# A change to a kernel

A Trainium2 kernel in raw Bass. Each change is traced through the code before it is run; then its result is given, and at the end why.

## The inputs

From the reference program:

~~~python
kernel_name = 'mk_conv_preact_d4_conv_nchw128_921e75'
~~~

The reference program's inputs, by name, type and shape:

~~~text
x: float32 [4, 128, 128, 128]
L0_conv_ln_w: float32 [128]
L0_conv_ln_b: float32 [128]
L0_conv_W_in: float32 [512, 128]
L0_conv_conv_w: float32 [256, 4]
L0_conv_conv_b: float32 [256]
L0_conv_W_xproj: float32 [40, 256]
L0_conv_W_dt: float32 [256, 8]
L0_conv_b_dt: float32 [256]
L0_conv_A_log: float32 [256, 16]
L0_conv_D: float32 [256]
L0_conv_W_out: float32 [128, 256]
L1_conv_w_kg: float32 [36, 32, 3, 3]
L1_conv_b_kg: float32 [36]
L1_conv_w_pw: float32 [128, 32, 1, 1]
L1_conv_b_pw: float32 [128]
L2_conv_weight: float32 [8, 128, 128, 3, 3]
L2_conv_bias_e: float32 [8, 128]
L2_conv_fc_w: float32 [8, 128]
L2_conv_fc_b: float32 [8]
L2_conv_se_w1: float32 [16, 128]
L2_conv_se_w2: float32 [128, 16]
L3_conv_weight: float32 [128, 128, 3, 3]
L3_conv_conv_bias: float32 [128]
L3_conv_bias: float32 [1]
~~~

## The kernel

This version passes the check below. Parts that the changes do not touch are left out, as marked.

~~~python
from contextlib import ExitStack
import numpy as np
import concourse.bass as bass
from concourse import mybir
from concourse.bass import ds
F32 = mybir.dt.float32
F32R = mybir.dt.float32r
ALU = mybir.AluOpType
ACT = mybir.ActivationFunctionType
BATCH, C, H, W = 4, 128, 128, 128
ROWS = 4
T = ROWS * W
TILES = H // ROWS
HALVES = 2
DS = 16
TAPS = 9
MODES = 16
RING = 2
DEEP = 4
LEAD = 3
BC_BANKS = 3
PADW = W + 2
LN_EXP = "natural_log_exp_and_others"
EXP_TANH = "exp_and_others"
# ... lines 25 to 64 left out
def build(nc, io, out):
    ctx = ExitStack()
    with ctx:
        def sb(name, shape, dt=F32):
            return ctx.enter_context(nc.sbuf_tensor(name, shape, dt))
        def sem(name):
            return ctx.enter_context(nc.semaphore(name))
# ... lines 72 to 98 left out
        ARENA = 27660
        arena = sb("arena", [C, ARENA])
        at = [0]
        def take(n, k=None):
            a = arena[:, at[0]:at[0] + n]
            at[0] += n
            assert at[0] <= ARENA
            return a
        def halves(n=T):
            return take(HALVES * n).rearrange("p (h t) -> p h t", h=HALVES)
# ... lines 109 to 111 left out
        u, zs, delta = ([halves() for _ in range(2)] for _ in range(3))
        hst = [halves() for _ in range(RING)]
        dA, dBu, prod = ([halves() for _ in range(DEEP)] for _ in range(3))
        b_sb = [take(T) for _ in range(RING)]
        at[0] = 0
        w2 = take(TAPS * C).rearrange("p (k o) -> p k o", k=TAPS)
        w3 = take(TAPS * C).rearrange("p (k o) -> p k o", k=TAPS)
        se_w1, se_w2 = take(C), take(C)
        tab_a = take(TILES * 32)
        tab_b = take(T)
        fw, fh, rot = take(32), take(64), take(4 * 512)
        win = [take(6 * PADW).rearrange("p (r w) -> p r w", r=6) for _ in range(2)]
        sum_pool, sum_dve = take(T), take(T)
        gated = [take(T) for _ in range(2)]
        over = take(4608)
        prods = over.rearrange("p (k t) -> p k t", k=TAPS)
        row_t = [over[:, T * k:T * (k + 1)] for k in range(2)]
        g_norm = [over[:, T * (k + 2):T * (k + 3)] for k in range(2)]
        over = take(4608)
        dft_w = over[:, 0:4096].rearrange("p (h f) -> p h f", h=H)
        x_tap = over.rearrange("p (k f) -> p k f", k=TAPS)
        dft_wt = take(4096).rearrange("p (f c) -> p f c", f=32)
        rot_tmp = gated[0]
        o_t = take(T).rearrange("p (j k) -> p j k", j=4)
        ta = [take(32) for _ in range(2)]
        low = [take(C) for _ in range(2)]
        out_buf = [sum_pool, sum_dve]
        bank = [ctx.enter_context(nc.psum_tensor(f"bank{k}", [C, T], F32)) for k in range(8)]
        work0, work1 = bank[0], bank[1]
        b_ps, c_ps, y_ps = bank[2:4], bank[4:6], bank[6:8]
        names = """weights_in tables_in late_in prep_pool prep_dve prep_pe prep_act
            stats_done mv_ready gmean_ps gmean_ready gvar_ready gvar_ps glog_ready grstd_ready gn_ready
            g_ready cen_ready sq_ready var_ready lnv_ready rs_ready xn_ready xin_ready xin_evac hist_done
            z_ready z_evac zs_ready tap_done thu_ready u_ready xdbl_ready dts_ready hh_ready l_ready
            dt_ready v_done abs_done exp_done sp_ready delta_ready du_ready
            bbc_ready bs_ready dbu_ready da_ready scan_ready st_saved cbc_ready prod_ready prod_used
            yd_ready yz_ready proj_ready x0_upd
            win1 kern_ready kh_ready kl_ready bc_ready prod1_ready addp_done sump_ready addd_done
            sumd_ready pw_ready x1_upd
            avg_ready se1_ps se1_ready se2_ps seexp_ready seadd_ready se_ready seb_ready
            win2 conv2_ready gated_ready x2_upd
            g3_ready rowt_ps rowt_ready dftw_ps dftw_ready dftt_ps dftt_ready spec_ps
            xt_ready rot1_done rot2_done o_ps o_ready ta_ready low_ps low_ready
            win3 conv3_ready out_ready pads_done""".split()
        S = {n: sem(n) for n in names}
        x_in = [sem(f"x_in{k}") for k in range(8)]
        stored = [sem(f"stored{p}") for p in range(2)]
        def px(i, rows=ROWS, up=0):
            return xres[:, ds(W * (1 - up) + T * i, rows * W)]
        def pairs(eng, tile):
            tile(0, 0, 0, 2)
            tile(1, 1, 1, 2)
            with eng.Fori(1, TILES // 2 - 1) as k:
                tile(2 * k, 0, 2, 2)
                tile(2 * k + 1, 1, 2, 2)
            tile(TILES - 2, 0, 2, 1)
            tile(TILES - 1, 1, 2, 0)
        loads = [
            (square[:, :], io["t_square"]), (w_in[:, :], io["w_in"]),
            (w_x[:, :, 0:8], io["w_x"][:, :, 0:8]), (w_x[:, :, 32:64], io["w_x"][:, :, 8:40]),
            (w_x[:, :, 64:96], io["w_x"][:, :, 8:40]), (w_dt[0:8, :, :], io["w_dt"]),
            (w_out[:, :, :], io["w_out"]), (a_neg[:, :, :], io["a_log"]),
            (conv_w[:, :, :], io["conv_w"]), (ln_w, io["ln_w"]), (ln_b, io["ln_b"]),
            (conv_b, io["conv_b"]), (dt_b, io["b_dt"]), (d_skip, io["d"]),
            (b_kg[0:36, :], io["b_kg"]), (b_kg[64:100, :], io["b_kg"]), (b_pw, io["b_pw"]),
            (b_e, io["b_e"]), (b_l3, io["b_l3"]), (b_one, io["b_one"].partition_broadcast(C)),
            (arena[:, 0:TAPS * C], io["t_tap_sel"]), (arena[:, 2048:2048 + 2 * DS], io["t_state_sel"]),
        ]
        for g in range(4):
            lo = 32 * g
            for first in (0, 64):
                loads.append((w_kg[lo:lo + 32, :, first + TAPS * g:first + TAPS * (g + 1)], io["w_kg"][g]))
            loads.append((w_pw[lo:lo + 32, lo:lo + 32], io["w_pw"][g]))
        loaded = 16 * len(loads)
        block = ctx.enter_context(nc.Block())
        @block.sync
        def _(sp):
            for name in ("bs_ready", "st_saved", "prod_ready", "dbu_ready"):
                sp.sem_inc(S[name], RING)
            for name in ("scan_ready", "prod_used"):
                sp.sem_inc(S[name], DEEP)
            sp.sem_inc(S["prod1_ready"], BC_BANKS)
            for p in range(2):
                sp.sem_inc(stored[p], 16)
            sp.wait_ge(S["prep_pool"], 5)
            for dst, src in loads:
                sp.dma_start(dst, src).then_inc(S["weights_in"], 16)
            with sp.Fori(0, BATCH) as b:
                for p in range(2):
                    sp.wait_ge(stored[p], 16 * (TILES // 2) * b + 16)
                for k in range(8):
                    sp.dma_start(xres[:, W + 2048 * k:W + 2048 * (k + 1)],
                                 io["x"][ds(b, 1), :, 2048 * k:2048 * (k + 1)].rearrange("b c t -> (b c) t")
                                 ).then_inc(x_in[k], 16)
                sp.wait_ge(S["x0_upd"], TILES * (b + 1))
                for dst, src in ((w2, io["w2"]), (w3, io["w3"]), (se_w1, io["se_w1"]), (se_w2, io["se_w2"]),
                                 (tab_a, io["t_ta"]), (tab_b, io["t_tb"]), (fw, io["t_fw"]), (fh, io["t_fh"]),
                                 (rot, io["t_rot"].partition_broadcast(C))):
                    sp.dma_start(dst, src).then_inc(S["late_in"], 16)
                def store(i, p, seen, left):
                    sp.wait_ge(S["out_ready"], TILES * b + i + 1)
                    sp.dma_start(out[ds(b, 1), :, ds(T * i, T)].rearrange("b c t -> (b c) t"),
                                 out_buf[p]).then_inc(stored[p], 16)
                pairs(sp, store)
            for p in range(2):
                sp.wait_ge(stored[p], 16 * (TILES // 2) * BATCH + 16)
        @block.tensor
        def _(pe):
            def mm(dst, lhs, rhs, start=True, stop=True):
                return pe.matmul(dst, lhs, rhs, start=start, stop=stop)
# ... lines 222 to 226 left out
            with pe.Fori(0, BATCH) as b:
                def group_norm(layer):
                    s = 4 * b + layer + 1
                    pe.wait_ge(S["mv_ready"], s)
                    mm(work0[:, 0:1], groupmat, mv[:, 0:1]).then_inc(S["gmean_ps"], 1)
                    pe.wait_ge(S["gvar_ready"], s)
                    mm(work1[:, 0:1], groupmat, gvar).then_inc(S["gvar_ps"], 1)
                group_norm(0)
                def front(t, step, first=False):
                    if step == 11:
                        pe.wait_ge(S["g_ready"], t + 1)
                        if not first:
                            pe.wait_ge(S["v_done"], 2 * t)
                        mm(work1[:, :], center, g_tile).then_inc(S["cen_ready"], 1)
                    if step == 13:
                        pe.wait_ge(S["sq_ready"], t + 1)
                        mm(work0[:, :], meanmat, sq).then_inc(S["var_ready"], 1)
                def back(t, r, step, seen=0):
# ... lines 245 to 254 left out
                    if step == 7:
# ... lines 256 to 258 left out
                        pe.wait_ge(S["u_ready"], t + 1)
                        mm(work0[:, :], w_x[:, 0, :], u[r][:, 0, :], stop=False)
                        mm(work0[:, :], w_x[:, 1, :], u[r][:, 1, :], start=False).then_inc(S["xdbl_ready"], 1)
                    if step == 9:
                        pe.wait_ge(S["z_evac"], 2 * t + 2)
# ... lines 264 to 267 left out
                def post(t, left):
                    if left:
                        pe.wait_ge(S["z_evac"], 2 * t + 5)
                    pe.wait_ge(S["yz_ready"], t + 1)
                    mm(work0[:, :], w_out[:, 0, :], yd[:, 0, :], stop=False)
                    mm(work0[:, :], w_out[:, 1, :], yd[:, 1, :], start=False).then_inc(S["proj_ready"], 1)
                def bcast_b(t, r, n):
                    q = DS * t + n
                    if n == 0:
                        pe.wait_ge(S["l_ready"], t + 1)
                    pe.wait_ge(S["bs_ready"], q + 1)
                    mm(b_ps[n % 2][:, :], state_sel[:, n:n + 1].broadcast_to([C, C]), hl[r][:, :]).then_inc(S["bbc_ready"], 1)
                def bcast_c(t, r, n):
                    q = DS * t + n
                    pe.wait_ge(S["prod_ready"], q + 1)
                    mm(c_ps[n % 2][:, :], state_sel[:, DS + n:DS + n + 1].broadcast_to([C, C]), hl[r][:, :]).then_inc(S["cbc_ready"], 1)
                def sum_y(t, n, wait_y):
                    q = DS * t + n
                    pe.wait_ge(S["prod_ready"], q + 1 + RING)
                    if wait_y:
                        pe.wait_ge(S["yd_ready"], t)
                    for h in range(HALVES):
                        m = mm(y_ps[h][:, :], ident, prod[n % DEEP][:, h, :], start=(n == 0), stop=(n == DS - 1))
                    m.then_inc(S["prod_used"], 1)
# ... lines 292 to 300 left out
                def tile0(i, p, seen, left):
                    t = TILES * b + i
                    for n in range(DS):
# ... lines 304 to 310 left out
                        elif left:
                            bcast_c(t + 1, 1 - p, 0)
                        if seen and n == 0:
                            sum_y(t - 1, DS - 1, False)
                        if n >= 1:
                            sum_y(t, n - 1, n == 1 and seen)
                        if left:
                            back(t + 1, 1 - p, n, seen)
                        if n == 5 and seen:
                            post(t - 1, left)
                        if left == 2:
                            front(t + 2, n)
                pairs(pe, tile0)
                sum_y(t0 + TILES - 1, DS - 1, False)
                pe.wait_ge(S["x0_upd"], t0 + TILES - 1)
                post(t0 + TILES - 1, 0)
                group_norm(1)
                def kern(t, p, k):
                    if k == 0:
                        pe.wait_ge(S["win1"], t + 1)
                    m = mm(bank[2 + p][:, :].rearrange("p (r w) -> p r w", r=ROWS), w_kg[:, k, :],
                           win[p][:, k // 3:k // 3 + ROWS, k % 3:k % 3 + W], start=(k == 0), stop=(k == TAPS - 1))
                    if k == TAPS - 1:
                        m.then_inc(S["kern_ready"], 1)
                def pointwise(t, p):
                    pe.wait_ge(S["sump_ready"], t + 1)
                    mm(bank[p][:, :], w_pw[:, :], sum_pool, stop=False)
                    pe.wait_ge(S["sumd_ready"], t + 1)
                    mm(bank[p][:, :], w_pw[:, :], sum_dve, start=False).then_inc(S["pw_ready"], 1)
                for k in range(TAPS):
                    kern(t0, 0, k)
                def tile1(i, p, seen, left):
                    t = TILES * b + i
                    for k in range(TAPS):
                        if k == 0:
                            pe.wait_ge(S["kl_ready"], t + 1)
                        pe.wait_ge(S["prod1_ready"], TAPS * t + k + 1)
                        mm(bank[4 + k % BC_BANKS][:, :], tap_sel[:, k, :], hl[p][:, :]).then_inc(S["bc_ready"], 1)
                        if left:
                            kern(t + 1, 1 - p, k)
                        if k == 4 and seen:
                            pointwise(t - 1, 1 - p)
                pairs(pe, tile1)
# ... lines 354 to 359 left out
                mm(work1[:, 0:1], se_w2, se_mid).then_inc(S["se2_ps"], 1)
                def conv(dst, w, p, k, stop):
                    return mm(dst[:, :].rearrange("p (r w) -> p r w", r=ROWS), w[:, k, :],
                              win[p][:, k // 3:k // 3 + ROWS, k % 3:k % 3 + W], start=(k == 0), stop=stop)
                def tile2(i, p, seen, left):
                    t = TILES * b + i
                    pe.wait_ge(S["win2"], t + 1)
                    if seen == 2:
                        pe.wait_ge(S["gated_ready"], t - 1)
                    for k in range(TAPS):
                        m = conv(bank[2 + p], w2, p, k, k == TAPS - 1)
                    m.then_inc(S["conv2_ready"], 1)
                pairs(pe, tile2)
                group_norm(3)
                def spectrum(i, p, seen, left):
                    t = TILES * b + i
                    pe.wait_ge(S["g3_ready"], t + 1)
                    if seen == 2:
                        pe.wait_ge(S["rowt_ready"], t - 1)
                    for r in range(ROWS):
                        m = pe.transpose(bank[2 + p][:, W * r:W * (r + 1)], g_norm[p][:, W * r:W * (r + 1)], ident)
                    m.then_inc(S["rowt_ps"], 1)
                    if seen:
                        dft_rows(t - 1, 1 - p)
                    if not left:
                        dft_rows(t, p)
                def dft_rows(t, p):
                    pe.wait_ge(S["rowt_ready"], t + 1)
                    for r in range(ROWS):
                        m = mm(bank[4 + p][:, 32 * r:32 * (r + 1)], row_t[p][:, W * r:W * (r + 1)], fw)
                    m.then_inc(S["dftw_ps"], 1)
                pairs(pe, spectrum)
                pe.wait_ge(S["dftw_ready"], t0 + TILES)
                for j in range(8):
                    if j >= 2:
                        pe.wait_ge(S["dftt_ready"], 8 * b + j - 1)
                    for f in range(4):
                        m = pe.transpose(bank[2 + j % 2][:, C * f:C * (f + 1)], dft_w[:, :, 4 * j + f], ident)
                    m.then_inc(S["dftt_ps"], 1)
                pe.wait_ge(S["dftt_ready"], 8 * (b + 1))
                for fy in range(MODES):
                    mm(work0[:, 32 * fy:32 * (fy + 1)], dft_wt[:, 2 * fy, :], fh[:, 0:32], stop=False)
                    m = mm(work0[:, 32 * fy:32 * (fy + 1)], dft_wt[:, 2 * fy + 1, :], fh[:, 32:64], start=False)
                m.then_inc(S["spec_ps"], 1)
                for k in range(TAPS):
                    pe.wait_ge(S["xt_ready"], TAPS * b + k + 1)
                    for j in range(4):
                        m = mm(bank[2 + j][:, 0:C], x_tap[:, k, C * j:C * (j + 1)], w3[:, k, :],
                               start=(k == 0), stop=(k == TAPS - 1))
                m.then_inc(S["o_ps"], 1)
                def low_rows(t, p):
                    pe.wait_ge(S["ta_ready"], t + 1)
                    for j in range(4):
                        m = mm(bank[6 + p][32 * j:32 * (j + 1), 0:C], ta[p], o_t[:, j, :])
                    m.then_inc(S["low_ps"], 1)
                pe.wait_ge(S["o_ready"], b + 1)
                low_rows(t0, 0)
                def tile3(i, p, seen, left):
                    t = TILES * b + i
                    pe.wait_ge(S["win3"], t + 1)
                    if seen == 2:
                        pe.wait_ge(S["out_ready"], t - 1)
                    for k in range(TAPS):
                        conv(bank[4 + p], w3, p, k, False)
                    if left:
                        low_rows(t + 1, 1 - p)
                    pe.wait_ge(S["low_ready"], t + 1)
                    mm(bank[4 + p][:, :], low[p], tab_b, start=False).then_inc(S["conv3_ready"], 1)
                pairs(pe, tile3)
        @block.scalar
        def _(act):
            act.preload_act_table_set(LN_EXP)
            act.wait_ge(S["weights_in"], loaded)
            act.activation(a_neg[:, :, :], a_neg[:, :, :], ACT.Exp).then_inc(S["prep_act"], 1)
            with act.Fori(0, BATCH) as b:
                def group_norm(layer):
                    s = 4 * b + layer + 1
                    act.wait_ge(S["gvar_ps"], s)
                    act.activation(glog, work1[:, 0:1], ACT.Ln, bias=eps_gn).then_inc(S["glog_ready"], 1)
                    act.wait_ge(S["glog_ready"], s)
                    act.activation(grstd, glog, ACT.Exp, scale=-0.5).then_inc(S["grstd_ready"], 1)
                act.preload_act_table_set(LN_EXP)
                group_norm(0)
                def front(t, step):
                    if step == 12:
                        act.wait_ge(S["cen_ready"], t + 1)
                        act.activation(sq, work1[:, :], ACT.Square).then_inc(S["sq_ready"], 1)
                    if step == 14:
                        act.wait_ge(S["var_ready"], t + 1)
                        act.activation(rs, work0[:, :], ACT.Ln, bias=eps_gn).then_inc(S["lnv_ready"], 1)
                        act.wait_ge(S["lnv_ready"], t + 1)
                        act.activation(rs, rs, ACT.Exp, scale=-0.5).then_inc(S["rs_ready"], 1)
                def back(t, r, step, seen=0, start=False):
                    if step == 1:
                        if start:
                            prev = zero3.rearrange("p (h t) -> p h t", h=HALVES)
                        else:
                            act.wait_ge(S["tap_done"], 6 * t)
                            prev = xin[:, :, T:T + 3]
                        act.activation(xin[:, :, 0:3], prev, ACT.Copy).then_inc(S["hist_done"], 1)
                        act.wait_ge(S["hist_done"], t + 1)
                        if seen:
# ... lines 462 to 483 left out
                    if step == 8:
                        act.wait_ge(S["xdbl_ready"], t + 1)
                        act.activation(dts, work0[:, :], ACT.Copy).then_inc(S["dts_ready"], 1)
                        act.activation(hl[r][:, :], work0[:, :], ACT.Copy).then_inc(S["hh_ready"], 1)
                    if step == 10:
                        act.wait_ge(S["zs_ready"], t + 1)
# ... lines 490 to 500 left out
                def copy_b(t, n):
                    q = DS * t + n
                    act.wait_ge(S["bbc_ready"], q + 1)
                    act.wait_ge(S["dbu_ready"], q + 1)
                    act.activation(b_sb[n % 2], b_ps[n % 2][:, :], ACT.Copy).then_inc(S["bs_ready"], 1)
                def decay(t, r, n):
                    q = DS * t + n
                    if n == 0:
                        act.wait_ge(S["delta_ready"], t + 1)
                    act.wait_ge(S["scan_ready"], q + 1)
                    for h in range(HALVES):
                        a = act.activation(dA[n % DEEP][:, h, :], delta[r][:, h, :], ACT.Exp,
                                           scale=a_neg[:, h, n:n + 1])
                    a.then_inc(S["da_ready"], 1)
# ... lines 515 to 543 left out
                def head(t, p):
                    act.wait_ge(S["kern_ready"], t + 1)
                    act.activation(hl[p][:, :], bank[2 + p][:, :], ACT.Identity, bias=b_kg).then_inc(S["kh_ready"], 1)
                head(t0, 0)
                def tile1(i, p, seen, left):
                    if left:
                        head(TILES * b + i + 1, 1 - p)
# ... lines 551 to 554 left out
                act.wait_ge(S["se2_ps"], b + 1)
                act.activation(se_exp, work1[:, 0:1], ACT.Exp, scale=-1.0).then_inc(S["seexp_ready"], 1)
                act.wait_ge(S["seb_ready"], b + 1)
                def tile2(i, p, seen, left):
                    t = TILES * b + i
                    act.wait_ge(S["conv2_ready"], t + 1)
                    if seen == 2:
                        act.wait_ge(S["x2_upd"], t - 1)
                    act.activation(gated[p], bank[2 + p][:, :], ACT.Identity, scale=se,
                                   bias=se_b).then_inc(S["gated_ready"], 1)
                pairs(act, tile2)
                group_norm(3)
                def spectrum(i, p, seen, left):
                    t = TILES * b + i
                    act.wait_ge(S["rowt_ps"], t + 1)
                    if seen == 2:
                        act.wait_ge(S["dftw_ps"], t - 1)
                    act.activation(row_t[p], bank[2 + p][:, :], ACT.Copy).then_inc(S["rowt_ready"], 1)
                pairs(act, spectrum)
                for j in range(8):
                    act.wait_ge(S["dftt_ps"], 8 * b + j + 1)
                    act.activation(dft_wt[:, 4 * j:4 * (j + 1), :],
                                   bank[2 + j % 2][:, :].rearrange("p (f c) -> p f c", f=4),
                                   ACT.Copy).then_inc(S["dftt_ready"], 1)
                act.wait_ge(S["o_ps"], b + 1)
                for j in range(4):
                    a = act.activation(o_t[:, j, :], bank[2 + j][:, 0:C], ACT.Copy)
                a.then_inc(S["o_ready"], 1)
                def tile3(i, p, seen, left):
                    t = TILES * b + i
                    act.wait_ge(S["low_ps"], t + 1)
                    if seen == 2:
                        act.wait_ge(S["conv3_ready"], t - 1)
                    act.activation(low[p], bank[6 + p][:, 0:C], ACT.Copy).then_inc(S["low_ready"], 1)
                pairs(act, tile3)
        @block.gpsimd
        def _(pool):
            for m in (w_x[:, :, :], w_dt[:, :, :], w_kg[:, :, :], w_pw[:, :]):
                pool.memset(m, 0.0).then_inc(S["prep_pool"], 1)
            pool.memset(ones[:, :], 1.0)
            pool.memset(cols[:, :], 0.0).then_inc(S["prep_pool"], 1)
            with pool.Fori(0, BATCH) as b:
                def input_gain(t, r, start=False):
                    pool.wait_ge(S["delta_ready"], t + 1)
                    if not start:
                        pool.wait_ge(S["dbu_ready"], DS * t + RING)
                    pool.tensor_tensor(du, delta[r], u[r], ALU.mult).then_inc(S["du_ready"], 1)
                def drive(t, n):
                    q = DS * t + n
                    if n == 0:
                        pool.wait_ge(S["du_ready"], t + 1)
                    pool.wait_ge(S["bs_ready"], q + 1 + RING)
                    pool.wait_ge(S["scan_ready"], q + 1)
                    pool.tensor_tensor(dBu[n % DEEP], du, b_sb[n % 2].unsqueeze(1).broadcast_to([C, HALVES, T]),
                                       ALU.mult).then_inc(S["dbu_ready"], 1)
                def save(t, n):
                    pool.wait_ge(S["scan_ready"], DS * t + n + 1 + DEEP)
                    pool.tensor_tensor(state[:, :, n:n + 1], hst[n % 2][:, :, T - 1:T], ones2,
                                       ALU.mult).then_inc(S["st_saved"], 1)
                def gate(t, r):
                    pool.wait_ge(S["yd_ready"], t + 1)
                    pool.wait_ge(S["zs_ready"], t + 1)
                    pool.tensor_tensor(yd, yd, zs[r], ALU.mult).then_inc(S["yz_ready"], 1)
                t0 = TILES * b
                input_gain(t0, 0, start=True)
                for n in range(LEAD):
                    drive(t0, n)
                def tile0(i, p, seen, left):
                    t = TILES * b + i
                    for n in range(DS):
                        ahead = n + LEAD
                        if left and ahead == DS:
                            input_gain(t + 1, 1 - p)
                        if ahead < DS:
                            drive(t, ahead)
                        elif left:
                            drive(t + 1, ahead - DS)
                        save(t, n)
                        if n == 1 and seen:
                            gate(t - 1, 1 - p)
                pairs(pool, tile0)
                gate(t0 + TILES - 1, 1)
                def tile1(i, p, seen, left):
                    t = TILES * b + i
                    pool.wait_ge(S["prod1_ready"], TAPS * t + 4 + BC_BANKS)
                    pool.tensor_tensor(prods[:, 0:2, :], prods[:, 0:2, :], prods[:, 2:4, :],
                                       ALU.add).then_inc(S["addp_done"], 1)
                    pool.wait_ge(S["addp_done"], t + 1)
                    if seen:
                        pool.wait_ge(S["pw_ready"], t)
                    pool.tensor_tensor(sum_pool, prods[:, 0, :], prods[:, 1, :], ALU.add).then_inc(S["sump_ready"], 1)
                pairs(pool, tile1)
                pool.wait_ge(S["late_in"], 16 * 9 * (b + 1))
                pool.wait_ge(S["o_ready"], b + 1)
                def tile3(i, p, seen, left):
                    t = TILES * b + i
                    if seen == 2:
                        pool.wait_ge(S["low_ps"], t - 1)
                    pool.tensor_tensor(ta[p], tab_a[:, ds(32 * i, 32)], ones[:, 0:1].broadcast_to([C, 32]),
                                       ALU.mult).then_inc(S["ta_ready"], 1)
                pairs(pool, tile3)
        @block.vector
        def _(dve):
            done = S["prep_dve"]
# ... lines 659 to 677 left out
            with dve.Fori(0, BATCH) as b:
                def tile_stats(i):
                    dve.bn_stats(stats[:, ds(i, 1), :].rearrange("p a s -> p (a s)"), px(i)).then_inc(S["stats_done"], 1)
                def group_norm(layer):
                    s = 4 * b + layer + 1
# ... lines 683 to 693 left out
                    dve.wait_ge(S["grstd_ready"], s)
                def normalise(dst, src):
                    return dve.tensor_scalar(dst, src, gmean, grstd, ALU.subtract, ALU.mult)
                def window(i, p, counter):
                    normalise(win[p][:, :, 1:W + 1],
                              px(i, 6, 1).rearrange("p (r w) -> p r w", r=6)).then_inc(S[counter], 1)
                def pad_rows(layer):
                    for r in (0, H + 1):
                        dve.tensor_scalar(xres[:, W * r:W * (r + 1)], ident, 0.0, gmean, ALU.mult,
                                          ALU.add).then_inc(S["pads_done"], 1)
                    dve.wait_ge(S["pads_done"], 6 * b + 2 * layer)
# ... lines 705 to 709 left out
                def taps(t, r, k):
                    for h in range(HALVES):
                        if k < 2:
                            dve.wait_ge(S["tap_done"], 6 * t + 2 * (2 - k) - 1 + h)
                        dve.scalar_tensor_tensor(out=u[r][:, h, :], in0=xin[:, h, k:k + T],
                                                 scalar=conv_w[:, h, k:k + 1], in1=u[r][:, h, :],
                                                 op0=ALU.mult, op1=ALU.add).then_inc(S["tap_done"], 1)
                def front(t, i, step, first=False):
                    if step == 10:
                        if not first:
                            dve.wait_ge(S["u_ready"], t)
                        normalise(g_tile, px(i)).then_inc(S["g_ready"], 1)
                    if step == 15:
                        dve.wait_ge(S["rs_ready"], t + 1)
                        dve.tensor_tensor(xn, work1[:, :], rs, ALU.mult).then_inc(S["xn_ready"], 1)
# ... lines 725 to 744 left out
                def post(t, i, r, step):
# ... lines 746 to 752 left out
                    if step == 6:
                        dve.wait_ge(S["proj_ready"], t + 1)
                        dve.tensor_tensor(px(i), work0[:, :], px(i), ALU.add).then_inc(S["x0_upd"], 1)
                    if step == 8:
                        dve.wait_ge(S["x0_upd"], t + 1)
                        tile_stats(i)
                def scan(t, n, start):
                    q = DS * t + n
                    dve.wait_ge(S["da_ready"], q + 1)
                    dve.wait_ge(S["dbu_ready"], q + 1 + RING)
                    dve.wait_ge(S["st_saved"], q + 1)
                    dve.wait_ge(S["prod_ready"], q + 1)
                    for h in range(HALVES):
                        a = dve.tensor_tensor_scan(hst[n % 2][:, h, :], dA[n % DEEP][:, h, :], dBu[n % DEEP][:, h, :],
                                                   0.0 if start else state[:, h, n:n + 1], ALU.mult, ALU.add)
                    a.then_inc(S["scan_ready"], 1)
                def read_out(t, n):
                    q = DS * t + n
                    dve.wait_ge(S["scan_ready"], q + 1 + DEEP)
                    dve.wait_ge(S["cbc_ready"], q + 1)
                    dve.wait_ge(S["prod_used"], q + 1)
                    dve.tensor_tensor(prod[n % DEEP], hst[n % 2], c_ps[n % 2][:, :].unsqueeze(1).broadcast_to(
                        [C, HALVES, T]), ALU.mult).then_inc(S["prod_ready"], 1)
                t0 = TILES * b
                for step in range(DS):
# ... lines 778 to 782 left out
                def tile0(i, p, seen, left):
                    t = TILES * b + i
                    for n in range(DS):
                        if n + 1 < DS:
                            scan(t, n + 1, not seen)
                        elif left:
                            scan(t + 1, 0, False)
                        read_out(t, n)
                        if left:
# ... lines 792 to 804 left out
                def rest(t, p):
                    dve.wait_ge(S["kh_ready"], t + 1)
                    dve.scalar_tensor_tensor(out=hl[p][64:128, :], in0=bank[2 + p][64:128, :],
                                             scalar=b_kg[64:128, :], in1=hl[p][64:128, :].bitcast(F32),
                                             op0=ALU.add, op1=ALU.subtract).then_inc(S["kl_ready"], 1)
                def update1(t, i, p):
                    dve.wait_ge(S["pw_ready"], t + 1)
                    dve.scalar_tensor_tensor(out=px(i), in0=bank[p][:, :], scalar=b_pw, in1=px(i),
                                             op0=ALU.add, op1=ALU.add).then_inc(S["x1_upd"], 1)
                window(0, 0, "win1")
                rest(t0, 0)
                def tile1(i, p, seen, left):
                    t = TILES * b + i
                    if left:
                        window(i + 1, 1 - p, "win1")
                    for k in range(TAPS):
                        q = TAPS * t + k
                        dve.wait_ge(S["bc_ready"], q + 1)
                        dve.tensor_tensor(prods[:, k, :].rearrange("p (r w) -> p r w", r=ROWS),
                                          bank[4 + k % BC_BANKS][:, :].rearrange("p (r w) -> p r w", r=ROWS),
                                          win[p][:, k // 3:k // 3 + ROWS, k % 3:k % 3 + W],
                                          ALU.mult).then_inc(S["prod1_ready"], 1)
                        if k == 6 and seen:
                            update1(t - 1, i - 1, 1 - p)
                    if seen:
# ... lines 830 to 849 left out
                dve.tensor_scalar(se, se_exp, 1.0, None, ALU.add).then_inc(S["seadd_ready"], 1)
                dve.wait_ge(S["seadd_ready"], b + 1)
                dve.reciprocal(se, se).then_inc(S["se_ready"], 1)
                dve.wait_ge(S["se_ready"], b + 1)
                dve.tensor_tensor(se_b, b_e, se, ALU.mult).then_inc(S["seb_ready"], 1)
                def update2(t, i, p):
                    dve.wait_ge(S["gated_ready"], t + 1)
                    dve.tensor_tensor(px(i), gated[p], px(i), ALU.add).then_inc(S["x2_upd"], 1)
                    dve.wait_ge(S["x2_upd"], t + 1)
                    tile_stats(i)
                window(0, 0, "win2")
                def tile2(i, p, seen, left):
                    t = TILES * b + i
                    if left:
                        if seen:
                            dve.wait_ge(S["conv2_ready"], t)
                        window(i + 1, 1 - p, "win2")
                    if seen:
                        dve.wait_ge(S["win2"], t + (2 if left else 1))
                        update2(t - 1, i - 1, 1 - p)
                pairs(dve, tile2)
                update2(t0 + TILES - 1, TILES - 1, 1)
                group_norm(3)
                pad_rows(3)
                def spectrum(i, p, seen, left):
                    t = TILES * b + i
                    if seen == 2:
                        dve.wait_ge(S["rowt_ps"], t - 1)
                    normalise(g_norm[p], px(i)).then_inc(S["g3_ready"], 1)
                    if seen:
                        keep_rows(t - 1, i - 1, 1 - p)
                    if not left:
                        keep_rows(t, i, p)
                def keep_rows(t, i, p):
                    dve.wait_ge(S["dftw_ps"], t + 1)
                    dve.tensor_copy(dft_w[:, ds(ROWS * i, ROWS), :],
                                    bank[4 + p][:, 0:32 * ROWS].rearrange("p (h f) -> p h f", h=ROWS)
                                    ).then_inc(S["dftw_ready"], 1)
                pairs(dve, spectrum)
                def rotate(dst, src, axis, k):
                    cos, sin = (rot[:, T * (2 * axis + a):T * (2 * axis + a + 1)] for a in range(2))
                    x4, s4, r4 = (v.rearrange("p (y r x) -> p y r x", y=MODES, r=2) for v in (src, sin, rot_tmp))
                    q = (TAPS - 1) * b + k
                    for r in range(2):
                        a = dve.tensor_tensor(r4[:, :, r, :], x4[:, :, 1 - r, :], s4[:, :, r, :], ALU.mult)
                    dve.tensor_tensor(dst, src, cos, ALU.mult).then_inc(S["rot1_done"], 1)
                    dve.wait_ge(S["rot1_done"], q)
                    dve.tensor_tensor(dst, dst, rot_tmp, ALU.add).then_inc(S["xt_ready"], 1)
                dve.wait_ge(S["spec_ps"], b + 1)
                dve.tensor_copy(x_tap[:, 0, :], work0[:, :]).then_inc(S["xt_ready"], 1)
                for k in range(1, TAPS):
                    axis, of = (1, k - 1) if k % 3 else (0, k - 3)
                    dve.wait_ge(S["xt_ready"], TAPS * b + k)
                    rotate(x_tap[:, k, :], x_tap[:, of, :], axis, k)
                window(0, 0, "win3")
                def store_tile(t, i, p):
                    dve.wait_ge(S["conv3_ready"], t + 1)
                    dve.wait_ge(stored[p], 8 * (t - p) + 16)
                    dve.scalar_tensor_tensor(out=out_buf[p], in0=bank[4 + p][:, :], scalar=b_l3, in1=px(i),
                                             op0=ALU.add, op1=ALU.add).then_inc(S["out_ready"], 1)
                def tile3(i, p, seen, left):
                    t = TILES * b + i
                    if left:
                        if seen:
                            dve.wait_ge(S["conv3_ready"], t)
                        window(i + 1, 1 - p, "win3")
                    if seen:
                        store_tile(t - 1, i - 1, 1 - p)
                pairs(dve, tile3)
                store_tile(t0 + TILES - 1, TILES - 1, 1)
_SHAPE = (BATCH, C, H, W)
def kernel(**inputs):
    from concourse import bacc
    from concourse.bass_utils import run_bass_kernel_spmd
    x = {k: np.asarray(v) for k, v in inputs.items()}
    def halves(a):
        return a.reshape(HALVES, C, -1).transpose(1, 0, 2)
    def column(a):
        return a.reshape(-1, 1)
    def taps(a):
        return a.reshape(a.shape[0], a.shape[1], TAPS).transpose(1, 2, 0)
    arrays = {
        "x": x["x"].reshape(BATCH, C, H * W),
        "w_in": x["L0_conv_W_in"].T, "w_x": halves(x["L0_conv_W_xproj"].T),
        "w_dt": x["L0_conv_W_dt"].T.reshape(8, HALVES, C), "w_out": halves(x["L0_conv_W_out"].T),
        "a_log": halves(x["L0_conv_A_log"]), "conv_w": halves(x["L0_conv_conv_w"]),
        "ln_w": column(x["L0_conv_ln_w"]), "ln_b": column(x["L0_conv_ln_b"]),
        "conv_b": x["L0_conv_conv_b"].reshape(HALVES, C).T, "b_dt": x["L0_conv_b_dt"].reshape(HALVES, C).T,
        "d": x["L0_conv_D"].reshape(HALVES, C).T,
        "w_kg": x["L1_conv_w_kg"].reshape(4, TAPS, 32, TAPS).transpose(0, 2, 3, 1),
        "b_kg": column(x["L1_conv_b_kg"]), "w_pw": x["L1_conv_w_pw"].reshape(4, 32, 32).transpose(0, 2, 1),
# ... lines 941 to 943 left out
        "se_w2": np.pad(x["L2_conv_se_w2"].T, ((0, C - 16), (0, 0))),
        "w3": taps(x["L3_conv_weight"]), "b_l3": column(x["L3_conv_conv_bias"]),
        "b_one": x["L3_conv_bias"].reshape(1, 1),
        **{k: v.astype(np.float32) for k, v in shape_tables().items()},
    }
    arrays = {f"in_{k}": np.ascontiguousarray(v) for k, v in arrays.items()}
    nc = bacc.Bacc("TRN2", target_bir_lowering=False, num_devices=1)
    io = {k[3:]: nc.dram_tensor(k, v.shape, F32, kind="ExternalInput").ap() for k, v in arrays.items()}
    out = nc.dram_tensor("out", (BATCH, C, H * W), F32, kind="ExternalOutput").ap()
# ... lines 953 to 956 left out
~~~

## The check

Each version is built for the chip and then run in the instruction-level simulator with its race detector on. The run must end, and the outputs must be finite and agree with the reference within bounds. A version can fail by a data race, a semaphore race, a deadlock, NaN or inf, wrong values, a read of memory that it has not written, or a refusal by the build. The simulator fills memory that was never written with NaN and refuses most reads of bytes that still belong to an earlier tile.

## Change 1, to the kernel above

~~~diff
--- before.py
+++ after.py
@@ -139,6 +139,7 @@
         bank = [ctx.enter_context(nc.psum_tensor(f"bank{k}", [C, T], F32)) for k in range(8)]
         work0, work1 = bank[0], bank[1]
         b_ps, c_ps, y_ps = bank[2:4], bank[4:6], bank[6:8]
+        o_ps = bank[1:4] + bank[6:7]
         names = """weights_in tables_in late_in prep_pool prep_dve prep_pe prep_act
             stats_done mv_ready gmean_ps gmean_ready gvar_ready gvar_ps glog_ready grstd_ready gn_ready
             g_ready cen_ready sq_ready var_ready lnv_ready rs_ready xn_ready xin_ready xin_evac hist_done
@@ -186,7 +187,7 @@
         block = ctx.enter_context(nc.Block())
         @block.sync
         def _(sp):
-            for name in ("bs_ready", "st_saved", "prod_ready", "dbu_ready"):
+            for name in ("bs_ready", "st_saved", "prod_ready", "dbu_ready", "dftw_ready"):
                 sp.sem_inc(S[name], RING)
             for name in ("scan_ready", "prod_used"):
                 sp.sem_inc(S[name], DEEP)
@@ -385,11 +386,12 @@
                         dft_rows(t, p)
                 def dft_rows(t, p):
                     pe.wait_ge(S["rowt_ready"], t + 1)
+                    pe.wait_ge(S["dftw_ready"], t + 1)
                     for r in range(ROWS):
                         m = mm(bank[4 + p][:, 32 * r:32 * (r + 1)], row_t[p][:, W * r:W * (r + 1)], fw)
                     m.then_inc(S["dftw_ps"], 1)
                 pairs(pe, spectrum)
-                pe.wait_ge(S["dftw_ready"], t0 + TILES)
+                pe.wait_ge(S["dftw_ready"], t0 + TILES + RING)
                 for j in range(8):
                     if j >= 2:
                         pe.wait_ge(S["dftt_ready"], 8 * b + j - 1)
@@ -401,10 +403,16 @@
                     mm(work0[:, 32 * fy:32 * (fy + 1)], dft_wt[:, 2 * fy, :], fh[:, 0:32], stop=False)
                     m = mm(work0[:, 32 * fy:32 * (fy + 1)], dft_wt[:, 2 * fy + 1, :], fh[:, 32:64], start=False)
                 m.then_inc(S["spec_ps"], 1)
+                def conv3(t, p):
+                    pe.wait_ge(S["win3"], t + 1)
+                    for k in range(TAPS):
+                        conv(bank[4 + p], w3, p, k, False)
+                conv3(t0, 0)
+                conv3(t0 + 1, 1)
                 for k in range(TAPS):
                     pe.wait_ge(S["xt_ready"], TAPS * b + k + 1)
                     for j in range(4):
-                        m = mm(bank[2 + j][:, 0:C], x_tap[:, k, C * j:C * (j + 1)], w3[:, k, :],
+                        m = mm(o_ps[j][:, 0:C], x_tap[:, k, C * j:C * (j + 1)], w3[:, k, :],
                                start=(k == 0), stop=(k == TAPS - 1))
                 m.then_inc(S["o_ps"], 1)
                 def low_rows(t, p):
@@ -416,11 +424,9 @@
                 low_rows(t0, 0)
                 def tile3(i, p, seen, left):
                     t = TILES * b + i
-                    pe.wait_ge(S["win3"], t + 1)
                     if seen == 2:
                         pe.wait_ge(S["out_ready"], t - 1)
-                    for k in range(TAPS):
-                        conv(bank[4 + p], w3, p, k, False)
+                        conv3(t, p)
                     if left:
                         low_rows(t + 1, 1 - p)
                     pe.wait_ge(S["low_ready"], t + 1)
@@ -578,7 +584,7 @@
                                    ACT.Copy).then_inc(S["dftt_ready"], 1)
                 act.wait_ge(S["o_ps"], b + 1)
                 for j in range(4):
-                    a = act.activation(o_t[:, j, :], bank[2 + j][:, 0:C], ACT.Copy)
+                    a = act.activation(o_t[:, j, :], o_ps[j][:, 0:C], ACT.Copy)
                 a.then_inc(S["o_ready"], 1)
                 def tile3(i, p, seen, left):
                     t = TILES * b + i
@@ -623,13 +629,13 @@
                     t = TILES * b + i
                     for n in range(DS):
                         ahead = n + LEAD
+                        save(t, n)
                         if left and ahead == DS:
                             input_gain(t + 1, 1 - p)
                         if ahead < DS:
                             drive(t, ahead)
                         elif left:
                             drive(t + 1, ahead - DS)
-                        save(t, n)
                         if n == 1 and seen:
                             gate(t - 1, 1 - p)
                 pairs(pool, tile0)
@@ -873,9 +879,10 @@
                 pad_rows(3)
                 def spectrum(i, p, seen, left):
                     t = TILES * b + i
-                    if seen == 2:
-                        dve.wait_ge(S["rowt_ps"], t - 1)
-                    normalise(g_norm[p], px(i)).then_inc(S["g3_ready"], 1)
+                    if left:
+                        if seen:
+                            dve.wait_ge(S["rowt_ps"], t)
+                        normalise(g_norm[1 - p], px(i + 1)).then_inc(S["g3_ready"], 1)
                     if seen:
                         keep_rows(t - 1, i - 1, 1 - p)
                     if not left:
@@ -885,7 +892,10 @@
                     dve.tensor_copy(dft_w[:, ds(ROWS * i, ROWS), :],
                                     bank[4 + p][:, 0:32 * ROWS].rearrange("p (h f) -> p h f", h=ROWS)
                                     ).then_inc(S["dftw_ready"], 1)
+                normalise(g_norm[0], px(0)).then_inc(S["g3_ready"], 1)
                 pairs(dve, spectrum)
+                window(0, 0, "win3")
+                window(1, 1, "win3")
                 def rotate(dst, src, axis, k):
                     cos, sin = (rot[:, T * (2 * axis + a):T * (2 * axis + a + 1)] for a in range(2))
                     x4, s4, r4 = (v.rearrange("p (y r x) -> p y r x", y=MODES, r=2) for v in (src, sin, rot_tmp))
@@ -901,7 +911,6 @@
                     axis, of = (1, k - 1) if k % 3 else (0, k - 3)
                     dve.wait_ge(S["xt_ready"], TAPS * b + k)
                     rotate(x_tap[:, k, :], x_tap[:, of, :], axis, k)
-                window(0, 0, "win3")
                 def store_tile(t, i, p):
                     dve.wait_ge(S["conv3_ready"], t + 1)
                     dve.wait_ge(stored[p], 8 * (t - p) + 16)
@@ -909,9 +918,8 @@
                                              op0=ALU.add, op1=ALU.add).then_inc(S["out_ready"], 1)
                 def tile3(i, p, seen, left):
                     t = TILES * b + i
-                    if left:
-                        if seen:
-                            dve.wait_ge(S["conv3_ready"], t)
+                    if left and seen:
+                        dve.wait_ge(S["conv3_ready"], t)
                         window(i + 1, 1 - p, "win3")
                     if seen:
                         store_tile(t - 1, i - 1, 1 - p)
~~~

### Trace

1. The hunks in order.
 - `o_ps = bank[1:4] + bank[6:7]`: a list of PSUM banks 1, 2, 3, 6.
 - SP seeds `dftw_ready` with RING = 2.
 - PE `dft_rows` gains `wait_ge(S["dftw_ready"], t + 1)`; the wait after the pairs becomes `t0 + TILES + RING`.
 - PE: new `conv3`, called for t0 and t0+1 before the x_tap products (banks 4, 5; `win[0]`, `win[1]`; `win3`). The products now go to `o_ps`.
 - PE `tile3`: `conv3(t, p)` sits under `if seen == 2`.
 - ACT evacuates `o_ps[j]` into `o_t`.
 - Pool `tile0`: `save(t, n)` moves ahead of `input_gain` and `drive`.
 - DVE `spectrum`: `normalise` runs one tile ahead; tile 0 is issued before the pairs.
 - DVE: `window(0, 0, "win3")` and `window(1, 1, "win3")` move before the rotations; `tile3` issues `window(i + 1, ...)` only under `left and seen`.

2. `o_ps` and its operands. `bank` is a Python list, so the slices concatenate to four tensors, each used as `[:, 0:C]`, 512 bytes in one 2 KiB bank. The four groups open together lie in four separate banks, so no `start` clears another group's bits.
 - Bank 1's last earlier use is `group_norm(3)`: PE writes `work1[:, 0:1]`, ACT reads it for `glog`, then `grstd_ready`, then DVE's wait on it, then `g3_ready`, which PE waits on in `spectrum`. Closed.
 - Banks 2 and 3 last hold the dft_w transposes; `pe.wait_ge(S["dftt_ready"], 8 * (b + 1))` shows ACT has read all of them. Closed.
 - Bank 6 was last read by DVE in `tile1`. DVE increments `prod1_ready` on each read, and Pool, PE's `pointwise` and `update1` follow it before layer 2. Closed.

3. After `o_ps`. ACT waits `o_ps >= b + 1` and increments `o_ready` on its fourth copy; the queue is strict FIFO by the Trainium skill's PSUM page, and all four copies precede the increment. PE waits `o_ready >= b + 1` before `low_rows(t0, 0)`, which writes bank 6. The next write of bank 1 is in batch b+1. Banks 1 and 6 therefore meet no collision.

4. Does opening banks 4 and 5 before the products break their accumulation? `conv(..., k == 0 start, stop False)` opens bank 4 for t0 and bank 5 for t0+1. Until `mm(bank[4 + p][:, :], low[p], tab_b, start=False)`, PE writes only banks 1, 2, 3, 6 and 7. A first matmul clears bits over its own bank only, as the Trainium skill's PSUM page states, so both partial sums survive. The `dftw_ready >= t0 + 34` wait earlier on PE means 2 seeds plus t0 + 32 copies, so every DVE read of banks 4 and 5 in this batch is done before the conv writes.

5. The `dftw_ready` counts. With b = 0, `dft_rows(0)` waits 1 and `dft_rows(1)` waits 2: the seeds meet both. `dft_rows(2)` waits 3: one copy, `keep_rows(0)`, has left bank 4. `dft_rows(15)` waits 16: 14 copies, tiles 0..13, so bank 5's tile 13 is out. `dft_rows(31)` waits 32: 30 copies, tiles 0..29. For b = 1, t = 32 waits 33, already met at 34. Can a DVE increment stand in for a seed? DVE's first comes after `dftw_ps >= 1`, hence after PE passed the first wait; that wait can only be met by the single `sem_inc` of 2. No ambiguous meeting.

6. `spectrum` on DVE. Before the pairs, tile 0 goes to `g_norm[0]`. At i = 0 (seen 0, left 2) tile 1 goes to `g_norm[1]` with no wait; its last PE reads belong to the previous batch. At i = 1 the wait is `rowt_ps >= t0 + 1`: tile 0's transposes are done, and tile 2 overwrites `g_norm[0]`. At i = 15 it is `t0 + 15`: tile 14 is done, and tile 16 takes slot 0. At i = 30 (left 1) tile 31 is written after tile 29. At i = 31 nothing is written. `g3_ready` rises 1 + 31 = 32 times.

7. Is there a cycle in `spectrum`? DVE at tile t needs `rowt_ps >= t`, then `dftw_ps >= t` for `keep_rows(t-1)`. PE at tile t transposes t, whose `g3_ready` came at DVE step t-1, then runs `dft_rows(t-1)`, needing copies through t-3, made at DVE step t-2. ACT's `row_t` copy needs `dftw_ps >= t - 1`, an earlier tile. PE's last `dft_rows(31)` needs copies through 29, from DVE step 30. Every edge goes backward.

8. Bank reuse in the transposes. `bank[2 + p]` at tile t needs `rowt_ready >= t - 1`, so ACT's copy of t-2 is done, and `row_t[p]` keeps its `dftw_ps` wait. Both lines stay.

9. The early `win3` windows. `win[0]` and `win[1]` were last read by conv2 of tiles 30 and 31. `update2(t0 + 31)` waits `gated_ready >= t0 + 32`; ACT raises that only after `conv2_ready`. The xres rows read are final: `x2_upd` is awaited in `update2`, and the pads in `pad_rows(3)`. The `win` buffers do not share arena bytes with x_tap, dft_w or rot. Pad columns are written outside this hunk.

10. PE waits `win3 >= t0 + 1` and `t0 + 2`. DVE issues both windows after its `keep_rows(31)` and before waiting on `spec_ps`, so neither waits for the other. `w3` arrives under `late_in`; PE's own wait for it may be in left-out lines 354 to 359. On printed lines, `rot` and the `ta` path wait through Pool, later than this conv. Is w3 ordered for PE? SP issues w2 and w3 together, and layer 2 reads w2 earlier on PE; the late weights `se_w1`, `se_w2` and `w2` need the same semaphore, whose intermediate counts identify no transfer. That wait, unseen, is not guessed at; `fw` in `dft_rows` precedes conv3 too and was already read before any later printed PE wait.

11. `tile3`. PE tile 0 and 1 skip `conv3`; from tile 2, `out_ready >= t - 1` means DVE read tile t-2 from that bank, then `win3 >= t + 1`. DVE: tile 0 issues no window; tile 1 waits `conv3_ready >= t0 + 1` and writes tile 2 into `win[0]`; tile 16 waits `t0 + 16` and writes tile 17; tile 30 writes tile 31; tile 31 writes none. Total 2 + 30 = 32. PE tile 0's `conv3_ready` needs `low_ready` and, through `low_rows(t + 1, 1 - p)`, `ta_ready >= t0 + 2`, which Pool raises without a `low_ps` wait, so DVE tile 1 proceeds. PE tile 2 needs window 2 from DVE tile 1 and `out_ready >= t0 + 1`, from `store_tile(t0)` in the same DVE step. No cycle.

12. Pool order. `save(t, n)` waits `scan_ready >= q + 5`, so scan q is complete; `drive` of q+3 then waits the weaker `scan_ready >= q + 4`. Does scan q need drive q+1 or later? `scan` waits `dbu_ready >= q + 3`: drive q. `copy_b(q)` needs drive q-2, which now follows `save(q-5)`. PE's `bcast_b(q)` needs `copy_b(q-2)`. At n = 13 `input_gain` follows `save(13)`, and scan 13 needs nothing from the next tile's gain. Parts of ACT's and PE's order (lines 515 to 543, 304 to 310) are left out; the printed dependencies leave five tiles of slack on `copy_b`, and the scan's own inputs run at most LEAD ahead.

13. Data in that swap: `save` reads `hst[n % 2]`, which scan q+2 overwrites only after `st_saved >= q + 3`, seed 2 plus q + 1 saves. `dBu[(q+3) % 4]` was read by scan q-1, complete. Save and drive increments keep their own order.

14. Weighing: no fault is found on any printed line. The riskiest new access is `conv3(t0, 0)` writing bank 4 before the products; it is closed by `pe.wait_ge(S["dftw_ready"], t0 + TILES + RING)` and, for the window, by `pe.wait_ge(S["win3"], t + 1)`. What remains is the Pool order against ACT lines that are left out. The forecast is a pass.

Verdict before the run: it passes the check (chance of passing: 88 in 100).

### Result

The version passed the check.

## Why change 1 passed

A near version failed with a data race:

~~~text
PsumBankConflict: PSUM bank conflict (core 0): PE WRITE(bank5) and the earlier DVE READ(bank5) both use PSUM bank 5, partitions 0-31, and nothing orders them: the earlier instruction is DVE instruction #2797 and engine PE is only synchronized with DVE instructions through #2796.
Prior Instruction I-6986 : DVE TensorCopy wait:S[dftw_ps]>=R[DVE_tmp_5846] out=[dt.float32@arena_set+18168:[[27660, 128], [1, 128]]] in=[dt.float32@bank5_set:[[512, 128], [1, 128]]]  update:S[dftw_ready]++1
[cut]
~~~

From that version to this one:

~~~diff
--- before.py
+++ after.py
@@ -188,5 +188,5 @@
         @block.sync
         def _(sp):
-            for name in ("bs_ready", "st_saved", "prod_ready", "dbu_ready"):
+            for name in ("bs_ready", "st_saved", "prod_ready", "dbu_ready", "dftw_ready"):
                 sp.sem_inc(S[name], RING)
             for name in ("scan_ready", "prod_used"):
@@ -387,9 +387,10 @@
                 def dft_rows(t, p):
                     pe.wait_ge(S["rowt_ready"], t + 1)
+                    pe.wait_ge(S["dftw_ready"], t + 1)
                     for r in range(ROWS):
                         m = mm(bank[4 + p][:, 32 * r:32 * (r + 1)], row_t[p][:, W * r:W * (r + 1)], fw)
                     m.then_inc(S["dftw_ps"], 1)
                 pairs(pe, spectrum)
-                pe.wait_ge(S["dftw_ready"], t0 + TILES)
+                pe.wait_ge(S["dftw_ready"], t0 + TILES + RING)
                 for j in range(8):
                     if j >= 2:
@@ -407,5 +408,4 @@
                     for k in range(TAPS):
                         conv(bank[4 + p], w3, p, k, False)
-                pe.wait_ge(S["dftw_ready"], t0 + TILES)
                 conv3(t0, 0)
                 conv3(t0 + 1, 1)
~~~

The weak spot is the reuse of banks 4 and 5 by `dft_rows`. In the passing kernel `g3_ready` protected it indirectly: DVE issued `normalise(t)` after `keep_rows(t-2)`, so PE's wait for the 32nd `g3_ready` of the batch covered `keep_rows(29)` before `dft_rows(31)` rewrote bank 5.

The change issues `normalise` one tile ahead. Tile 31 is now normalised in DVE step 30, before `keep_rows(29)` in that same step. In the loop, `dft_rows(t-1)` is still covered, because `normalise(t)` follows `keep_rows(t-3)`. The extra `dft_rows(31)` at the end has no further `g3_ready` to lean on.

The line that holds is `pe.wait_ge(S["dftw_ready"], t + 1)`. With the seed of 2, t = 31 in batch 0 waits for 32, which is 30 copies, tiles 0 to 29.

The near version lacks that wait and the seed. Its message names a DVE copy from bank 5 to arena offset 18168. `dft_w` starts at 14456, and 3712 / 128 = 29, so the copy is `keep_rows(29)`. PE is synchronised only through the DVE instruction before it, likely `normalise(31)`. The PE instruction's own line is cut from the message; by the code it is `dft_rows(31)`, since the next PE write of bank 5, in `conv3(t0 + 1, 1)`, waits for all 32 copies in the near version too.

The rule is the message's: two engines' accesses to one bank and quadrant must be ordered. The PSUM page says the same.

On a chip. No chip run of this version is shown, and a pass in the simulator leaves that open.

The trace in hindsight. The forecast was right. Step 5 decided it: "`dft_rows(31)` waits 32: 30 copies, tiles 0..29". It did not say that the early `normalise` makes this wait necessary, and step 14 named another access as riskiest.

Step 4, "PE writes only banks 1, 2, 3, 6 and 7": before bank 5's group closes, PE also writes bank 4.
Step 10, "`rot` and the `ta` path wait through Pool": Pool's wait gates only `ta_ready`, issued after `o_ready`, which follows the rotations; it does not order DVE's `rot` reads.
Step 12, "five tiles of slack on `copy_b`": these are states, 16 to a tile; drive q-2 follows `save(q-5)`.

Steps 10 and 12 left doubts on left-out lines; the pass settles both for the simulator only.

To carry over. When a producer is moved one tile ahead in a software pipeline, check which buffer reuse its semaphore had been ordering by program order, and recount the extra last trip after the loop, where no later increment covers it.
